# A change to a kernel

A Trainium2 kernel in Tile. Each change is traced through the code before it is run; then its result is given, and at the end why.

## The inputs

From the reference program:

~~~python
kernel_name = 'mk_decoder_preln_d1_seqx_r2_3ebc81'
~~~

The reference program's inputs, by name, type and shape:

~~~text
x: float32 [4, 2048, 512]
ctx_1024: float32 [4, 77, 512]
L0_attn_log_dt: float32 [64]
L0_attn_log_Lambda_real: float32 [64]
L0_attn_Lambda_imag: float32 [64]
L0_attn_V: complex64 [64, 64]
L0_attn_Vinv: complex64 [64, 64]
L0_xattn_Wq: float32 [512, 512]
L0_xattn_Wk: float32 [512, 512]
L0_xattn_Wv: float32 [512, 512]
L0_xattn_Wo: float32 [512, 512]
L0_ffn_W_exp: float32 [512, 2048]
L0_ffn_b_exp: float32 [2048]
L0_ffn_up_weights: float32 [11, 1024, 2, 2]
L0_ffn_up_bias: float32 [2048]
L0_ffn_down_weights: float32 [11, 1024, 2, 2]
L0_ffn_W_con: float32 [2048, 512]
L0_ffn_b_con: float32 [512]
L0_ffn_down_bias: float32 [512]
~~~

## The kernel

This version passes the check below.

~~~python
import math
from contextlib import ExitStack
import numpy as np
import concourse.bass as bass
import concourse.tile as tile
from concourse import mybir
from concourse.masks import make_identity
from concourse._compat import with_exitstack
F32 = mybir.dt.float32
I32 = mybir.dt.int32
AF = mybir.ActivationFunctionType
ALU = mybir.AluOpType
AX = mybir.AxisListType
P = 128
T, B, D = 4, 2048, 512
NS = 64
NK, NH, DH = 77, 16, 32
HID = 2048
NC = D // P
NB = HID // P
NU = B // P
HC = D + 1
LOW = 7
HIGH = 4
LN_EPS = 1e-5
MAGIC = 12582912.0
def _f32(v):
    return float(np.float32(v))
def _split(v, bits, n):
    out = []
    for _ in range(n - 1):
        m, e = math.frexp(v)
        s = math.ldexp(math.trunc(m * 2.0 ** bits), e - bits)
        out.append(s)
        v -= s
    return out + [_f32(v)]
def _exp(nc, pool, out, x, n):
    k = pool.tile([NS, n], F32, tag=f"exp_k{n}", name="exp_k")
    r = pool.tile([NS, n], F32, tag=f"exp_r{n}", name="exp_r")
    p = pool.tile([NS, n], F32, tag=f"exp_p{n}", name="exp_p")
    ki = pool.tile([NS, n], I32, tag=f"exp_i{n}", name="exp_i")
    nc.vector.tensor_scalar(k, x, 1.0 / math.log(2.0), MAGIC, ALU.mult, ALU.add)
    nc.vector.tensor_scalar(k, k, -MAGIC, None, ALU.add)
    nc.vector.tensor_scalar(k, k, -126.0, 127.0, ALU.max, ALU.min)
    hi, lo = _split(math.log(2.0), 12, 2)
    nc.vector.scalar_tensor_tensor(r, k, -hi, x, ALU.mult, ALU.add)
    nc.vector.scalar_tensor_tensor(r, k, -lo, r, ALU.mult, ALU.add)
    nc.vector.tensor_scalar(p, r, 1.0 / math.factorial(8), None, ALU.mult)
    for i in range(7, 0, -1):
        nc.vector.scalar_tensor_tensor(p, p, 1.0 / math.factorial(i), r, ALU.add, ALU.mult)
    nc.vector.tensor_scalar(k, k, 127.0, 8388608.0, ALU.add, ALU.mult)
    nc.vector.tensor_copy(ki, k)
    nc.vector.scalar_tensor_tensor(out, p, 1.0, ki.bitcast(F32), ALU.add, ALU.mult)
def _recurrence_taps(nc, pool, psum, ssm_vec, ssm_vt, ssm_vinv, gt):
    vec = pool.tile([NS, 3], F32, name="vec")
    vt = pool.tile([NS, 3, NS], F32, name="vt")
    pz = pool.tile([NS, 2, 2 * NS], F32, tag="pz", bufs=2, name="pz")
    nc.sync.dma_start(out=vec, in_=ssm_vec)
    nc.sync.dma_start(out=vt[:, 0:2, :], in_=ssm_vt)
    nc.sync.dma_start(out=pz, in_=ssm_vinv)
    e = pool.tile([NS, 2], F32, name="e")
    _exp(nc, pool, e, vec[:, 0:2], 2)
    dt = e[:, 0:1]
    th = pool.tile([NS, 2], F32, name="th")
    nc.vector.tensor_tensor(th[:, 0:1], e[:, 1:2], dt, ALU.mult)
    nc.vector.tensor_scalar(th[:, 0:1], th[:, 0:1], -1.0, None, ALU.mult)
    nc.vector.tensor_tensor(th[:, 1:2], vec[:, 2:3], dt, ALU.mult)
    mag = pool.tile([NS, 1], F32, name="mag")
    _exp(nc, pool, mag, th[:, 0:1], 1)
    k = pool.tile([NS, 1], F32, name="k")
    r = pool.tile([NS, 2], F32, name="r")
    nc.vector.tensor_scalar(k, th[:, 1:2], 0.5 / math.pi, MAGIC, ALU.mult, ALU.add)
    nc.vector.tensor_scalar(k, k, -MAGIC, None, ALU.add)
    prev = th[:, 1:2]
    for c in _split(2.0 * math.pi, 8, 5):
        nc.vector.scalar_tensor_tensor(r[:, 0:1], k, -c, prev, ALU.mult, ALU.add)
        prev = r[:, 0:1]
    nc.vector.tensor_scalar(r[:, 0:1], r[:, 0:1], -3.1415925, 3.1415925, ALU.max, ALU.min)
    nc.vector.tensor_scalar(r[:, 1:2], r[:, 0:1], 0.5, None, ALU.mult)
    sn = pool.tile([NS, 2], F32, name="sn")
    nc.scalar.activation(sn, r, AF.Sin)
    az = pool.tile([NS, 2], F32, name="az")
    nc.vector.tensor_tensor(az[:, 0:1], sn[:, 1:2], sn[:, 1:2], ALU.mult)
    nc.vector.tensor_scalar(az[:, 0:1], az[:, 0:1], -2.0, 1.0, ALU.mult, ALU.add)
    nc.vector.tensor_tensor(az[:, 0:1], az[:, 0:1], mag, ALU.mult)
    nc.vector.tensor_tensor(az[:, 1:2], sn[:, 0:1], mag, ALU.mult)
    nc.vector.tensor_scalar(vt[:, 2, :], vt[:, 1, :], -1.0, None, ALU.mult)
    nc.vector.tensor_scalar(pz, pz, dt, None, ALU.mult)
    nc.gpsimd.memset(gt, 0.0)
    for j in range(T):
        ps = psum.tile([P, 512], F32, tag="f", name="ps_g")
        nc.tensor.matmul(ps[:, 0:NS], lhsT=pz[:, 0, :], rhs=vt[:, 0, :], start=True, stop=False)
        nc.tensor.matmul(ps[:, 0:NS], lhsT=pz[:, 1, :], rhs=vt[:, 2, :], start=False, stop=True)
        for h in range(2):
            q = slice(h * NS, (h + 1) * NS)
            nc.vector.tensor_scalar(gt[q, j, q], ps[q, 0:NS], 2.0, None, ALU.mult)
        if j == T - 1:
            break
        rr = psum.tile([P, 512], F32, tag="f", name="ps_rr")[0:NS, 0 : 2 * NS]
        ri = psum.tile([P, 512], F32, tag="f", name="ps_ri")[0:NS, 0 : 2 * NS]
        nc.tensor.matmul(rr, lhsT=vt[:, 0, :], rhs=pz[:, 0, :], start=True, stop=False)
        nc.tensor.matmul(rr, lhsT=vt[:, 2, :], rhs=pz[:, 1, :], start=False, stop=True)
        nc.tensor.matmul(ri, lhsT=vt[:, 0, :], rhs=pz[:, 1, :], start=True, stop=False)
        nc.tensor.matmul(ri, lhsT=vt[:, 1, :], rhs=pz[:, 0, :], start=False, stop=True)
        nxt = pool.tile([NS, 2, 2 * NS], F32, tag="pz", bufs=2, name="pz_next")
        ti = pool.tile([NS, 2, 2 * NS], F32, tag="ti", name="ti")
        nc.vector.tensor_scalar(ti[:, 0, :], ri, az[:, 1:2], None, ALU.mult)
        nc.vector.scalar_tensor_tensor(nxt[:, 0, :], rr, az[:, 0:1], ti[:, 0, :], ALU.mult, ALU.subtract)
        nc.vector.tensor_scalar(ti[:, 1, :], rr, az[:, 1:2], None, ALU.mult)
        nc.vector.scalar_tensor_tensor(nxt[:, 1, :], ri, az[:, 0:1], ti[:, 1, :], ALU.mult, ALU.add)
        pz = nxt
def _keys_values(nc, psum, ctx_t, wk_t, wv_t, kbd, vsb, room):
    wk = room[:, 0, :].rearrange("p (c e) -> p c e", c=NC)
    wv = room[:, 1, :].rearrange("p (c e) -> p c e", c=NC)
    ct = room[:, 2, 0 : NC * T * NK].rearrange("p (c k) -> p c k", c=NC)
    nc.sync.dma_start(out=ct, in_=ctx_t.rearrange("(c p) k -> p c k", p=P))
    nc.sync.dma_start(out=wk, in_=wk_t.rearrange("(c p) e -> p c e", p=P))
    nc.sync.dma_start(out=wv, in_=wv_t.rearrange("(c p) e -> p c e", p=P))
    nc.gpsimd.memset(kbd, 0.0)
    for g in range(NC):
        ps = psum.tile([P, 512], F32, tag="h", name="ps_k")
        for c in range(NC):
            nc.tensor.matmul(ps[:, 0 : T * NK], lhsT=wk[:, c, g * P : (g + 1) * P], rhs=ct[:, c, :],
                             start=c == 0, stop=c == NC - 1)
        for j in range(4):
            q = slice(j * DH, (j + 1) * DH)
            nc.vector.tensor_copy(kbd[q, :, g, j * NK : (j + 1) * NK],
                                  ps[q, 0 : T * NK].rearrange("p (b k) -> p b k", b=T))
    for b in range(T):
        ps = psum.tile([P, 512], F32, tag="h", name="ps_v")
        for c in range(NC):
            nc.tensor.matmul(ps[0:NK, :], lhsT=ct[:, c, b * NK : (b + 1) * NK], rhs=wv[:, c, :],
                             start=c == 0, stop=c == NC - 1)
        nc.scalar.copy(vsb[:, b, :], ps[0:NK, :])
def _low_products(nc, low, transposed):
    e, off = low[:, 0 : 2 * NB], 2 * NB
    for s in range(1, LOW):
        n = 2 ** s
        w = low[:, off : off + NB * 2 * n]
        off += NB * 2 * n
        if transposed:
            v, old = w.rearrange("p (x c) -> p x c", c=2), e.unsqueeze(2).to_broadcast([P, NB * n, 2])
        else:
            v = w.rearrange("p (b r x) -> p b r x", b=NB, r=2)
            old = e.rearrange("p (b x) -> p b x", b=NB).unsqueeze(2).to_broadcast([P, NB, 2, n])
        nc.gpsimd.tensor_tensor(v, v, old, ALU.mult)
        e = w
    return e.rearrange("p (b x) -> p b x", b=NB)
def _high_products(nc, pool, high, by_end):
    e = None
    for q in range(HIGH):
        n = 2 ** q
        h = NB // (2 * n)
        new = pool.tile([P, NB, 2 * n], F32, tag=f"hp{q}", name=f"hp{q}")
        if by_end and q == HIGH - 1:
            v = new.rearrange("p (t l) (h f g) -> p h f g t l", h=h, f=2, t=2)
        else:
            v = new.rearrange("p (h f g) (t l) -> p h f g t l", h=h, f=2, t=2)
        for f in range(2):
            for to in range(2):
                c = high[:, q, :, 2 * to + f].rearrange("p (h l) -> p h l", h=h)
                if q == 0:
                    nc.gpsimd.tensor_copy(v[:, :, f, 0, to, :], c)
                    continue
                old = e.rearrange("p (h f g) l -> p h f g l", h=h, f=2)
                for i in range(h):
                    nc.gpsimd.tensor_tensor(v[:, i, f, :, to, :], old[:, i, f],
                                            c[:, i, :].unsqueeze(1).to_broadcast([P, n, n]), ALU.mult)
        e = new
    return e
def _regrouped(nc, pool, scratch, e, name):
    nc.sync.dma_start(out=scratch.rearrange("(b j) k -> j b k", j=P), in_=e)
    out = pool.tile([P, NB, NB], F32, tag="hp", bufs=2, name=name)
    nc.sync.dma_start(out=out, in_=scratch.rearrange("(p m) k -> p m k", m=NB))
    return out
def _prepare(nc, pool, banks, dram, ident, wexp_t, up_low, up_high, up_bias, dn_low, dn_high, wcon, wup, wdn, bias):
    sub = P // NB
    rows = dram.tile([HID, D], F32, name="rows_up")
    rows_dn = dram.tile([HID, D], F32, name="rows_dn")
    brow = dram.tile([2, HID], F32, name="brow")
    hscr = [dram.tile([HID, NB], F32, name=f"hscr{i}") for i in range(2)]
    t = wdn
    mask = pool.tile([P, sub], F32, name="mask")
    nc.vector.tensor_reduce(mask, ident.rearrange("p (b i) -> p i b", i=sub), AX.X, ALU.add)
    def evict(i, out, ps):
        if i % 2:
            nc.scalar.copy(out, ps)
        else:
            nc.vector.tensor_copy(out, ps)
    def diagonal(hp, m):
        bd = pool.tile([P, NB, sub], F32, tag="bd", bufs=3, name="bd")
        nc.gpsimd.tensor_tensor(bd, hp[:, m, :].unsqueeze(2).to_broadcast([P, NB, sub]),
                                mask.unsqueeze(1).to_broadcast([P, NB, sub]), ALU.mult)
        return bd.rearrange("p b i -> p (b i)")
    low = pool.tile([P, NB * 2 * (P - 1)], F32, tag="lowc", name="low_up")
    high = pool.tile([P, HIGH, NB // 2, 4], F32, tag="highc", bufs=2, name="high_up")
    ub = pool.tile([P, NB], F32, name="ub")
    b1 = pool.tile([P, NB], F32, name="b1")
    b2 = pool.tile([P, NB], F32, name="b2")
    nc.sync.dma_start(out=low, in_=up_low)
    nc.sync.dma_start(out=high, in_=up_high)
    nc.sync.dma_start(out=ub, in_=up_bias)
    src = wexp_t.rearrange("(b p) d -> p b d", p=P)
    nc.sync.dma_start(out=b1, in_=src[:, :, D])
    for i in range(4):
        nc.sync.dma_start(out=t[:, 4 * i : 4 * i + 4, :], in_=src[:, 4 * i : 4 * i + 4, 0:D])
    yield
    e = _low_products(nc, low, False)
    hp = _regrouped(nc, pool, hscr[0], _high_products(nc, pool, high, False), "hp_up")
    yield
    pb = banks()
    for b in range(NB):
        ps = banks()
        nc.tensor.matmul(ps, lhsT=e[:, b, :], rhs=t[:, b, :], start=True, stop=True)
        nc.tensor.matmul(pb[:, b : b + 1], lhsT=e[:, b, :], rhs=b1[:, b : b + 1], start=True, stop=True)
        evict(b, t[:, b, :], ps)
        nc.sync.dma_start(out=rows[b * P : (b + 1) * P, :], in_=t[:, b, :])
        if b % 4 == 3:
            yield
    nc.vector.tensor_copy(b1, pb[:, 0:NB])
    nc.sync.dma_start(out=brow[0, :].rearrange("(b p) -> p b", p=P), in_=b1)
    nc.sync.dma_start(out=b2, in_=brow[0, :].rearrange("(p m) -> p m", m=NB))
    back = rows.rearrange("(p m) d -> p m d", m=NB)
    for i in range(4):
        nc.sync.dma_start(out=t[:, 4 * i : 4 * i + 4, :], in_=back[:, 4 * i : 4 * i + 4, :])
    high = pool.tile([P, HIGH, NB // 2, 4], F32, tag="highc", bufs=2, name="high_dn")
    nc.sync.dma_start(out=high, in_=dn_high)
    yield
    hp_dn = _regrouped(nc, pool, hscr[1], _high_products(nc, pool, high, True), "hp_dn")
    low = pool.tile([P, NB * 2 * (P - 1)], F32, tag="lowc", name="low_dn")
    nc.sync.dma_start(out=low, in_=dn_low)
    e = _low_products(nc, low, True)
    yield
    pb = banks()
    for m in range(NB):
        bd = diagonal(hp, m)
        ps = banks().rearrange("p (c k) -> p c k", c=NC)
        for c in range(NC):
            nc.tensor.matmul(ps[:, c, :], lhsT=t[:, m, c * P : (c + 1) * P], rhs=bd, start=True, stop=True)
        nc.tensor.matmul(pb[:, m : m + 1], lhsT=bd, rhs=b2[:, m : m + 1], start=True, stop=True)
        evict(m, wup.rearrange("p c (k m) -> p m c k", m=NB)[:, m], ps)
        if m % 4 == 3:
            yield
    nc.vector.tensor_copy(b2, pb[:, 0:NB])
    nc.sync.dma_start(out=brow[1, :].rearrange("(p m) -> p m", m=NB), in_=b2)
    nc.sync.dma_start(out=b1, in_=brow[1, :].rearrange("(b p) -> p b", p=P))
    nc.vector.tensor_tensor(bias, b1, ub, ALU.add)
    src = wcon.rearrange("(p m) d -> p m d", m=NB)
    for i in range(4):
        nc.sync.dma_start(out=t[:, 4 * i : 4 * i + 4, :], in_=src[:, 4 * i : 4 * i + 4, :])
    yield
    for m in range(NB):
        ps = banks()
        nc.tensor.matmul(ps, lhsT=diagonal(hp_dn, m), rhs=t[:, m, :], start=True, stop=True)
        evict(m, t[:, m, :], ps)
        nc.sync.dma_start(out=rows_dn.rearrange("(p m) d -> p m d", m=NB)[:, m, :], in_=t[:, m, :])
        if m % 4 == 3:
            yield
    src = rows_dn.rearrange("(b p) d -> p b d", p=P)
    for i in range(4):
        nc.sync.dma_start(out=t[:, 4 * i : 4 * i + 4, :], in_=src[:, 4 * i : 4 * i + 4, :])
    yield
    for b in range(NB):
        ps = banks()
        nc.tensor.matmul(ps, lhsT=e[:, b, :], rhs=t[:, b, :], start=True, stop=True)
        evict(b, wdn[:, b, :], ps)
        if b % 4 == 3:
            yield
@with_exitstack
def kernel_body(ctx: ExitStack, tc: tile.TileContext, x, ctx_t, ssm_vec, ssm_vt, ssm_vinv, wq_t, wk_t, wv_t,
                        wo_t, wexp_t, up_low, up_high, up_bias, dn_low, dn_high, wcon, b_con, down_bias, out):
    nc = tc.nc
    const = ctx.enter_context(tc.tile_pool(name="const", bufs=1))
    xpool = ctx.enter_context(tc.tile_pool(name="x", bufs=2))
    work = ctx.enter_context(tc.tile_pool(name="work", bufs=2))
    small = ctx.enter_context(tc.tile_pool(name="small", bufs=2))
    dram = ctx.enter_context(tc.tile_pool(name="dram", bufs=1, space=bass.MemoryType.DRAM))
    psum = ctx.enter_context(tc.tile_pool(name="psum", bufs=2, space=bass.MemoryType.PSUM))
    psum_y = ctx.enter_context(tc.tile_pool(name="psum_y", bufs=1, space=bass.MemoryType.PSUM))
    ident = const.tile([P, P], F32, name="ident")
    gt = const.tile([P, T, P], F32, name="gt")
    kbd = const.tile([P, T, NC, 4 * NK], F32, name="kbd")
    vsb = const.tile([NK, T, D], F32, name="vsb")
    wq = const.tile([P, NC, D], F32, name="wq")
    wo = const.tile([P, NC, D], F32, name="wo")
    wup = const.tile([P, NC, HID], F32, name="wup")
    wdn = const.tile([P, NB, D], F32, name="wdn")
    hbias = const.tile([P, NB], F32, name="hbias")
    ybias = const.tile([P, D], F32, name="ybias")
    make_identity(nc, ident)
    def load_x(u):
        xt = xpool.tile([P, T, D], F32, tag="xt", name=f"xt{u}")
        nc.sync.dma_start(out=xt, in_=x[:, u * P : (u + 1) * P, :].rearrange("t p d -> p t d"))
        return xt
    def norm_stats(xt):
        st = small.tile([P, T, 6], F32, tag="st", name="st")
        mv = small.tile([P, T, 2], F32, tag="mv", name="mv")
        for t in range(T):
            nc.vector.bn_stats(st[:, t, :], xt[:, t, :])
            nc.vector.bn_aggr(mv[:, t, :], st[:, t, :])
        v = small.tile([P, T], F32, tag="v", name="v")
        vi = small.tile([P, T], I32, tag="vi", name="vi")
        y = small.tile([P, T], F32, tag="y", name="y")
        w = small.tile([P, T], F32, tag="w", name="w")
        nc.vector.tensor_scalar(v, mv[:, :, 1], LN_EPS, None, ALU.add)
        nc.vector.tensor_scalar(vi, v.bitcast(I32), 1, None, ALU.logical_shift_right)
        nc.vector.tensor_scalar(y.bitcast(I32), vi, -1.0, 1597463007.0, ALU.mult, ALU.add)
        nc.vector.tensor_scalar(v, v, -0.5, None, ALU.mult)
        for _ in range(3):
            nc.vector.tensor_tensor(w, y, v, ALU.mult)
            nc.vector.tensor_tensor(w, w, y, ALU.mult)
            nc.vector.scalar_tensor_tensor(y, w, 1.5, y, ALU.add, ALU.mult)
        return mv, y
    def norm_step(xt, mv, y, t, xnt):
        xn = work.tile([P, D], F32, tag="xn", name="xn")
        nc.vector.tensor_scalar(xn, xt[:, t, :], mv[:, t, 0:1], y[:, t : t + 1], ALU.subtract, ALU.mult)
        ps = psum.tile([P, NC, P], F32, tag="f", name="ps_t")
        for c in range(NC):
            nc.tensor.transpose(ps[:, c, :], xn[:, c * P : (c + 1) * P], ident)
        nc.scalar.copy(xnt[:, :, t, :], ps)
    def normed(xt, res):
        mv, y = norm_stats(xt)
        xnt = work.tile([P, NC, T, P], F32, tag="xnt", bufs=2, name="xnt")
        for t in range(T):
            norm_step(xt, mv, y, t, xnt)
            yield
        res.append(xnt)
    def front(u, xt, res):
        got = []
        yield from normed(xt, got)
        xnt = got.pop()
        for c in range(NC):
            ps = psum.tile([P, T, P], F32, tag="f", name="ps_s")
            for s in range(T):
                nc.tensor.matmul(ps[:, s:T, :], lhsT=xnt[:, c, s, :], rhs=gt[:, 0 : T - s, :],
                                 start=s == 0, stop=s == T - 1)
            xc = xt[:, :, c * P : (c + 1) * P]
            nc.vector.tensor_tensor(xc, ps, xc, ALU.add)
            yield
        yield from normed(xt, got)
        xnt = got.pop()
        qt = work.tile([P, NC, T, P], F32, tag="qt", bufs=1, name="qt")
        for g in range(NC):
            ps = psum.tile([P, T, P], F32, tag="f", name="ps_q")
            for c in range(NC):
                nc.tensor.matmul(ps, lhsT=wq[:, c, g * P : (g + 1) * P], rhs=xnt[:, c, :, :],
                                 start=c == 0, stop=c == NC - 1)
            nc.scalar.copy(qt[:, g, :, :], ps)
            yield
        probs = [None] * T
        for t in range(T + 1):
            if t < T:
                pr = work.tile([P, NH, NK], F32, tag="pr", name="pr")
                for g in range(NC):
                    ps = psum.tile([P, 512], F32, tag="f", name="ps_sc")
                    nc.tensor.matmul(ps[:, 0 : 4 * NK], lhsT=qt[:, g, t, :], rhs=kbd[:, t, g, :], start=True, stop=True)
                    sc = ps[:, 0 : 4 * NK].rearrange("p (j k) -> p j k", j=4)
                    mx = small.tile([P, 4], F32, tag="mx", bufs=4, name="mx")
                    pg = pr[:, 4 * g : 4 * g + 4, :]
                    nc.vector.tensor_reduce(mx, sc, AX.X, ALU.max)
                    nc.vector.tensor_tensor(pg, sc, mx.unsqueeze(2).to_broadcast([P, 4, NK]), ALU.subtract)
                    nc.scalar.activation(pg, pg, AF.Exp, scale=1.0 / math.sqrt(DH))
                sm = small.tile([P, NH], F32, tag="sm", name="sm")
                nc.vector.tensor_reduce(sm, pr, AX.X, ALU.add)
                nc.vector.reciprocal(sm, sm)
                nc.gpsimd.tensor_tensor(pr, pr, sm.unsqueeze(2).to_broadcast([P, NH, NK]), ALU.mult)
                probs[t] = pr
                yield
            if t == 0:
                continue
            pr, tt = probs[t - 1], t - 1
            po = psum.tile([P, NC, P], F32, tag="f", name="ps_o")
            for g in range(NC):
                pt_ps = psum.tile([P, 4, P], F32, tag="f", name="ps_pt")
                for j in range(4):
                    nc.tensor.transpose(pt_ps[0:NK, j, :], pr[:, 4 * g + j, :], ident)
                pt = work.tile([NK, 4, P], F32, tag="pt", bufs=3, name="pt")
                if g % 2:
                    nc.scalar.copy(pt, pt_ps[0:NK])
                else:
                    nc.vector.tensor_copy(pt, pt_ps[0:NK])
                for j in range(4):
                    h = 4 * g + j
                    nc.tensor.matmul(po[j * DH : (j + 1) * DH, g, :], lhsT=vsb[:, tt, h * DH : (h + 1) * DH],
                                     rhs=pt[:, j, :], start=True, stop=True, tile_position=(0, j * DH))
            ot = work.tile([P, NC, P], F32, tag="ot", name="ot")
            nc.vector.tensor_copy(ot, po)
            yield
            ps = psum.tile([P, D], F32, tag="f", name="ps_w")
            for g in range(NC):
                nc.tensor.matmul(ps, lhsT=ot[:, g, :], rhs=wo[:, g, :], start=g == 0, stop=g == NC - 1)
            nc.vector.tensor_tensor(xt[:, tt, :], ps, xt[:, tt, :], ALU.add)
            yield
        yield from normed(xt, got)
        nc.gpsimd.tensor_tensor(xt, xt, ybias.unsqueeze(1).to_broadcast([P, T, D]), ALU.add)
        res.append((u, xt, got.pop()))
    def feed_forward(u, xt, xnt, other):
        acc = [psum_y.tile([P, D], F32, tag=f"y{t}", name=f"ps_y{t}") for t in range(T)]
        def down(b, ht):
            for t in range(T):
                nc.tensor.matmul(acc[t], lhsT=ht[:, t, :], rhs=wdn[:, b, :], start=b == 0, stop=b == NB - 1)
        ht = None
        for b in range(NB):
            ps = psum.tile([P, T, P], F32, tag="h", name="ps_h")
            for c in range(NC):
                nc.tensor.matmul(ps, lhsT=wup[:, c, b * P : (b + 1) * P], rhs=xnt[:, c, :, :],
                                 start=c == 0, stop=c == NC - 1)
            if ht is not None:
                down(b - 1, ht)
            ht = ffn.tile([P, T, P], F32, tag="ht", bufs=3, name="ht")
            nc.scalar.activation(ht, ps, AF.Gelu, bias=hbias[:, b : b + 1])
            for _ in range(2):
                next(other, None)
        down(NB - 1, ht)
        for t in range(T):
            yo = ffn.tile([P, D], F32, tag="yo", name="yo")
            nc.vector.tensor_tensor(yo, acc[t], xt[:, t, :], ALU.add)
            nc.sync.dma_start(out=out[t, u * P : (u + 1) * P, :], in_=yo)
        for _ in other:
            pass
    turn = [0]
    def banks():
        turn[0] = (turn[0] + 1) % (T + 2)
        if turn[0] < T:
            return psum_y.tile([P, D], F32, tag=f"y{turn[0]}", name="ps_p")
        return psum.tile([P, D], F32, tag="h", name="ps_p")
    xts = {0: load_x(0)}
    ready = []
    with tc.tile_pool(name="prep", bufs=1) as pool:
        _recurrence_taps(nc, pool, psum, ssm_vec, ssm_vt, ssm_vinv, gt)
        prep = _prepare(nc, pool, banks, dram, ident, wexp_t, up_low, up_high, up_bias, dn_low, dn_high, wcon,
                        wup, wdn, hbias)
        next(prep)
        _keys_values(nc, psum, ctx_t, wk_t, wv_t, kbd, vsb, wup)
        nc.sync.dma_start(out=wq, in_=wq_t.rearrange("(c p) e -> p c e", p=P))
        nc.sync.dma_start(out=wo, in_=wo_t.rearrange("(c p) e -> p c e", p=P))
        db = pool.tile([P, D], F32, name="db")
        nc.sync.dma_start(out=ybias, in_=b_con.partition_broadcast(P))
        nc.sync.dma_start(out=db, in_=down_bias.partition_broadcast(P))
        nc.gpsimd.tensor_tensor(ybias, ybias, db, ALU.add)
        xts[1] = load_x(1)
        first = front(0, xts.pop(0), ready)
        for _ in prep:
            next(first, None)
        for _ in first:
            pass
    ffn = ctx.enter_context(tc.tile_pool(name="ffn", bufs=2))
    for u in range(NU):
        other = front(u + 1, xts.pop(u + 1), ready) if u + 1 < NU else iter(())
        feed_forward(*ready.pop(0), other)
        if u + 2 < NU:
            xts[u + 2] = load_x(u + 2)
def _low_coefs(w, transposed):
    part = np.arange(P)
    out = []
    order = range(LOW - 1, -1, -1) if transposed else range(LOW)
    for s in order:
        n = 2 ** s
        ws = w[s].reshape(NB, P // (2 * n), n, 2, 2)
        bit = (part >> s) & 1
        if transposed:
            got = ws[:, :, part & (n - 1)]
            got = got[:, :, part, bit]
            got = got.transpose(2, 0, 1, 3)
        else:
            got = ws[:, part >> (s + 1)]
            got = got.transpose(1, 4, 0, 3, 2)[part, bit]
        out.append(got.reshape(P, -1))
    return np.ascontiguousarray(np.concatenate(out, axis=1))
def _high_coefs(w):
    return np.ascontiguousarray(w[LOW:].reshape(HIGH, NB // 2, P, 4).transpose(2, 0, 1, 3))
def _layout(i):
    i = {k: np.asarray(v) for k, v in i.items()}
    v = np.ascontiguousarray(i["L0_attn_V"]).view(np.float32).reshape(NS, NS, 2)
    vinv = np.ascontiguousarray(i["L0_attn_Vinv"]).view(np.float32).reshape(NS, NS, 2).transpose(0, 2, 1)
    up, dn = i["L0_ffn_up_weights"], i["L0_ffn_down_weights"]
    arrays = {
        "x": i["x"],
        "ctx_t": i["ctx_1024"].transpose(2, 0, 1).reshape(D, T * NK),
        "ssm_vec": np.stack([i["L0_attn_log_dt"], i["L0_attn_log_Lambda_real"], i["L0_attn_Lambda_imag"]], axis=1),
        "ssm_vt": v.transpose(1, 2, 0),
        "ssm_vinv": np.concatenate([vinv, vinv], axis=2),
        "wq_t": i["L0_xattn_Wq"].T,
        "wk_t": i["L0_xattn_Wk"].T,
        "wv_t": i["L0_xattn_Wv"].T,
        "wo_t": i["L0_xattn_Wo"].T,
        "wexp_t": np.concatenate([i["L0_ffn_W_exp"].T, i["L0_ffn_b_exp"][:, None]], axis=1),
        "up_low": _low_coefs(up, False),
        "up_high": _high_coefs(up),
        "up_bias": i["L0_ffn_up_bias"].reshape(NB, P).T,
        "dn_low": _low_coefs(dn, True),
        "dn_high": _high_coefs(dn),
        "wcon": i["L0_ffn_W_con"],
        "b_con": i["L0_ffn_b_con"],
        "down_bias": i["L0_ffn_down_bias"],
    }
    return {k: np.ascontiguousarray(a) for k, a in arrays.items()}
def kernel(**inputs):
    import concourse.bacc as _bacc
    from concourse.bass_utils import run_bass_kernel_spmd as _run
    nc = _bacc.Bacc("TRN2", target_bir_lowering=False, num_devices=1)
    arrays, args = {}, []
    for name, a in _layout(inputs).items():
        arrays[f"in_{name}"] = a
        args.append(nc.dram_tensor(f"in_{name}", a.shape, mybir.dt.from_np(a.dtype), kind="ExternalInput").ap())
    args.append(nc.dram_tensor("out_0", (T, B, D), F32, kind="ExternalOutput").ap())
    with tile.TileContext(nc) as tc:
        kernel_body(tc, *args)
    r = _run(nc, [arrays], core_ids=[0])
    return r.results[0]["out_0"]
~~~

## The check

Each version is built for the chip and then run in the instruction-level simulator with its race detector on. The run must end, and the outputs must be finite and agree with the reference within bounds. A version can fail by a data race, a semaphore race, a deadlock, NaN or inf, wrong values, a read of memory that it has not written, or a refusal by the build. The simulator fills memory that was never written with NaN and refuses most reads of bytes that still belong to an earlier tile. Tile gives a tile its slot at its first write; tiles of one tag take their slots in the order in which the code first writes them, while other ready work may be reordered; a deadlock over slots is found when the kernel is built.

## Change 1, to the kernel above

~~~diff
--- before.py
+++ after.py
@@ -92,8 +92,9 @@
         nc.tensor.matmul(ps[:, 0:NS], lhsT=pz[:, 0, :], rhs=vt[:, 0, :], start=True, stop=False)
         nc.tensor.matmul(ps[:, 0:NS], lhsT=pz[:, 1, :], rhs=vt[:, 2, :], start=False, stop=True)
         for h in range(2):
-            q = slice(h * NS, (h + 1) * NS)
-            nc.vector.tensor_scalar(gt[q, j, q], ps[q, 0:NS], 2.0, None, ALU.mult)
+            if j + h < T:
+                q = slice(h * NS, (h + 1) * NS)
+                nc.vector.tensor_scalar(gt[q, j + h, :], ps[q, 0:NS], 2.0, None, ALU.mult)
         if j == T - 1:
             break
         rr = psum.tile([P, 512], F32, tag="f", name="ps_rr")[0:NS, 0 : 2 * NS]
@@ -188,7 +189,7 @@
         else:
             nc.vector.tensor_copy(out, ps)
     def diagonal(hp, m):
-        bd = pool.tile([P, NB, sub], F32, tag="bd", bufs=3, name="bd")
+        bd = pool.tile([P, NB, sub], F32, tag="bd", bufs=2, name="bd")
         nc.gpsimd.tensor_tensor(bd, hp[:, m, :].unsqueeze(2).to_broadcast([P, NB, sub]),
                                 mask.unsqueeze(1).to_broadcast([P, NB, sub]), ALU.mult)
         return bd.rearrange("p b i -> p (b i)")
@@ -278,7 +279,7 @@
     psum = ctx.enter_context(tc.tile_pool(name="psum", bufs=2, space=bass.MemoryType.PSUM))
     psum_y = ctx.enter_context(tc.tile_pool(name="psum_y", bufs=1, space=bass.MemoryType.PSUM))
     ident = const.tile([P, P], F32, name="ident")
-    gt = const.tile([P, T, P], F32, name="gt")
+    gt = const.tile([P, T, NS], F32, name="gt")
     kbd = const.tile([P, T, NC, 4 * NK], F32, name="kbd")
     vsb = const.tile([NK, T, D], F32, name="vsb")
     wq = const.tile([P, NC, D], F32, name="wq")
@@ -325,15 +326,33 @@
             norm_step(xt, mv, y, t, xnt)
             yield
         res.append(xnt)
+    def normed_pairs(xt, res):
+        mv, y = norm_stats(xt)
+        xpt = work.tile([P, T // 2, D // NS, P], F32, tag="xnt", bufs=2, name="xpt")
+        for i in range(T // 2):
+            xn = work.tile([P, D // NS, 2, NS], F32, tag="xp", name="xp")
+            for k in range(2):
+                t = 2 * i + k
+                nc.vector.tensor_scalar(xn[:, :, k, :], xt[:, t, :].rearrange("p (f n) -> p f n", n=NS),
+                                        mv[:, t, 0:1], y[:, t : t + 1], ALU.subtract, ALU.mult)
+            for h in range(2):
+                ps = psum.tile([P, NC, P], F32, tag="f", name="ps_t")
+                for f in range(NC):
+                    nc.tensor.transpose(ps[:, f, :], xn[:, NC * h + f, :, :].rearrange("p k n -> p (k n)"), ident)
+                nc.scalar.copy(xpt[:, i, NC * h : NC * h + NC, :], ps)
+            yield
+            yield
+        res.append(xpt)
     def front(u, xt, res):
         got = []
-        yield from normed(xt, got)
-        xnt = got.pop()
+        yield from normed_pairs(xt, got)
+        xpt = got.pop()
         for c in range(NC):
             ps = psum.tile([P, T, P], F32, tag="f", name="ps_s")
-            for s in range(T):
-                nc.tensor.matmul(ps[:, s:T, :], lhsT=xnt[:, c, s, :], rhs=gt[:, 0 : T - s, :],
-                                 start=s == 0, stop=s == T - 1)
+            for f in range(P // NS):
+                for i in range(T // 2):
+                    nc.tensor.matmul(ps[:, 2 * i : T, f * NS : (f + 1) * NS], lhsT=xpt[:, i, c * (P // NS) + f, :],
+                                     rhs=gt[:, 0 : T - 2 * i, :], start=i == 0, stop=i == T // 2 - 1)
             xc = xt[:, :, c * P : (c + 1) * P]
             nc.vector.tensor_tensor(xc, ps, xc, ALU.add)
             yield
@@ -374,7 +393,7 @@
                 pt_ps = psum.tile([P, 4, P], F32, tag="f", name="ps_pt")
                 for j in range(4):
                     nc.tensor.transpose(pt_ps[0:NK, j, :], pr[:, 4 * g + j, :], ident)
-                pt = work.tile([NK, 4, P], F32, tag="pt", bufs=3, name="pt")
+                pt = work.tile([NK, 4, P], F32, tag="pt", name="pt")
                 if g % 2:
                     nc.scalar.copy(pt, pt_ps[0:NK])
                 else:
@@ -434,7 +453,7 @@
         _keys_values(nc, psum, ctx_t, wk_t, wv_t, kbd, vsb, wup)
         nc.sync.dma_start(out=wq, in_=wq_t.rearrange("(c p) e -> p c e", p=P))
         nc.sync.dma_start(out=wo, in_=wo_t.rearrange("(c p) e -> p c e", p=P))
-        db = pool.tile([P, D], F32, name="db")
+        db = wup[:, 3, 0:D]
         nc.sync.dma_start(out=ybias, in_=b_con.partition_broadcast(P))
         nc.sync.dma_start(out=db, in_=down_bias.partition_broadcast(P))
         nc.gpsimd.tensor_tensor(ybias, ybias, db, ALU.add)
~~~

### Trace

1. Hunks in order.
- a. `_recurrence_taps`: the write becomes `gt[q, j + h, :]`, guarded by `j + h < T`.
- b. Tag "bd": bufs 3 to 2.
- c. `gt`: [128, 4, 128] to [128, 4, 64].
- d. New `normed_pairs`: `xpt` [128, 2, 8, 128] under tag "xnt", `xn` [128, 8, 2, 64] under new tag "xp" (2 bufs), PSUM tag "f".
- e. `front`: the `ps_s` matmuls loop over f and i, with `start=i == 0`, `stop=i == 1`.
- f. Tag "pt": bufs 3 to the pool's 2.
- g. `db` becomes `wup[:, 3, 0:D]`.

2. Hunks a and c: is all of `gt` written? `nc.gpsimd.memset(gt, 0.0)` covers it. Both halves of `ps` hold the same tap G_j, since `ssm_vinv` is `concatenate([vinv, vinv], axis=2)` and `pz_next` keeps both column halves alike. j=0 writes gt[0:64, 0] = G0 and gt[64:128, 1] = G0. j=2 writes gt[0:64, 2] = G2 and gt[64:128, 3] = G2. j=3 writes gt[0:64, 3] = G3 and skips h=1. So gt[64:128, 0] stays 0, the top half holds G_m and the bottom half G_(m-1). Shapes are [64, 64] on both sides, on equal partitions.

3. Hunk d, indices. `xn[:, f, k, :]` holds time 2i+k, features f·64..f·64+63. `xn[:, NC*h + f, :, :]` merged as `(k n)` is 128 contiguous columns. After the transpose, partition k·64+n of `xpt[:, i, F, :]` holds time 2i+k, feature F·64+n. h=0 fills F 0..3 and h=1 fills F 4..7, for i=0 and 1: all of `xpt` is written. It is 2·8·128·4 = 8192 B, the same as `xnt` at 4·4·128·4. The two yields per i give 4, as `normed` gave. The four transposes in one bank accumulate nothing.

4. Hunk e, the sum as intended. For i, output time 2i+m receives x_(2i)·G_m + x_(2i+1)·G_(m-1). Time 0: x0G0. Time 1: x0G1 + x1G0. Time 2: i=0 gives x0G2 + x1G1, i=1 gives x2G0 + 0. Time 3: x0G3 + x1G2, then x2G1 + x3G0. This is the old causal sum. `lhsT` index c·2+f runs 0..7, and output column c·128 + f·64 + n matches feature F·64+n. `rhs` is [128, 4, 64] for i=0 and [128, 2, 64] for i=1, matching `ps[:, 0:4, 64 cols]` and `ps[:, 2:4, 64 cols]`.

5. Hunk e, the written-bits. Two groups now share one bank; does the second start spoil the first? The Trainium skill, PSUM — Partial Sum Buffer, states that a start clears the bits of the whole bank on the written quadrants but not the data, that a strided output sets bits only on its own columns, and warns that two groups open at once cannot both start. Order: f=0,i=0 starts, writes columns t·128+0..63; f=0,i=1 adds on t=2,3 (columns 256..319, 384..447), bits set. f=1,i=0 starts, clears all bits, writes t·128+64..127; f=1,i=1 adds on 320..383 and 448..511, just set. f is the outer loop, so group 0 is complete before group 1 starts, and the same page says matmuls start and complete in program order. Group 0's data stay readable. All 512 columns are written before `tensor_tensor(xc, ps, xc, ALU.add)`.

6. Tag "xnt" slots. Each front takes three tiles in 2 slots. front(0): xpt slot A, second tile slot B, third waits for xpt's release, which follows the `ps_s` matmuls. front(1), inside `feed_forward(0)`: the third tile of front(0) holds A until b=15. xpt takes B, freed after `ps_q` of front(0). The second tile takes B again once the `ps_s` matmuls of xpt end; those precede it in the code. The third takes B after `ps_q`. At most two are live, so no cycle. Tag "xp": one tile per i, read by eight transposes that precede the next write.

7. Hunk b. Each `bd` is written on GpSimd and read by at most five matmuls of the same m. `bd` for m+2 waits on matmuls of m, which need only `banks()` slots freed by earlier evictions. No cycle with 2 slots.

8. Hunk f. `pt` for g is read by four matmuls into `po`. `po` holds one "f" slot, `pt_ps` cycles through the other. g=2's copy waits for g=0's matmuls, which need only `pt` of g=0 and `po`. The wait resolves.

9. Hunk g. `_keys_values` uses `room[:, 0]`, `room[:, 1]`, `room[:, 2]`; row 3 is free. `dma_start(out=db, ...)` writes `wup[:, 3, 0:512]` before the GpSimd add reads it. The first `evict(m, wup.rearrange(...)[:, m], ps)` is traced later, after `next(prep)`, in `for _ in prep`. It overwrites c=3 as a write after read on the same tile, which Tile orders; the add depends only on two DMAs. The 16 evictions rewrite all of row 3 before `feed_forward` reads it.

10. Space, in bytes per partition, since the shavings show a tight budget.
- const: ident 512, gt 1024, kbd 19712, vsb/wq/wo 24576, wup/wdn 65536, hbias 64, ybias 2048 = 113472.
- x: 16384.
- work: xn 4096, xnt 16384, xp 2·4096 = 8192, qt 8192, pr 2·4928 = 9856, pt 4096, ot 4096 = 54912.
- small: about 1000.
- prep: vt 768, pz 2048, ti 1024, mask 32, low 16256, high 2·512 = 1024, hp0..3 1920, hp 2048, bd 1024, small tiles about 700 = about 26850.
- Total about 212600.
Net change: +8192 − 1024 − 2048 − 512 − 2048 = +2560, so the passing version stood near 210050. The Trainium skill, SBUF — State Buffer, gives about 208 KiB usable, 212992 B. The margin is about 400 B.

11. The two estimates of step 10 decide this, so they are redone with each tile rounded to 32 B. small, per buf: st 96, mv 32, v/vi/y/w 128, sm 64 = 320, doubled 640, plus mx 4·32 = 768. prep small tiles: vec, e, th, mag, k, r, sn, az 256; eight exp tags 256; ub, b1, b2 192 = 704. prep = 26144 + 704 = 26848. Total 113472 + 16384 + 54912 + 768 + 26848 = 212384, about 400 B under about 212,800. The skill gives the limit as approximate, and the allocator's exact rounding and reserve are not among the printed lines. In the `ffn` phase, ht 6144 + yo 4096 replace prep, far below.

12. Weighing. Values, written-bits, slots and the `db` alias all close. The one open risk is SBUF space in the prep phase, where the printed sizes fit by about 400 B; a refusal would come first if a larger reserve applied. The riskiest new access is the second `start` in the `ps_s` bank, closed by `for f in range(P // NS)` standing outside the i loop. The forecast is a pass, with a build refusal for space as the alternative.

Verdict before the run: it passes the check (chance of passing: 66 in 100).

### Result

The version deadlocked.

~~~text
DeadlockException: Deadlock detected!
Tile xt2_2104 (needed by I-2105, InstDMACopy from kernel.py::294) is waiting for a slot of tag 'xt' of pool 'x' (bufs=2); all of that tag's slots are held by xt0_89, xt1_311.
Tile ps_p_625 (needed by I-626, InstMatmult from kernel.py::240) is waiting for a slot of tag 'y0' of pool 'psum_y' (bufs=1); all of that tag's slots are held by ps_p_571.
Tile bd_730 (needed by I-731, InstTensorTensor from kernel.py::193) is waiting for a slot of tag 'bd' (without tag= or offset=, a tile's tag is its name) of pool 'prep' (bufs=2); all of that tag's slots are held by bd_623, bd_713.
If the tiles on a line above must be live at the same time, raise bufs= for their tag or give some of them another tag.
  line 526, in kernel: with tile.TileContext(nc) as tc:
~~~

## Trying a fix

The line for tag 'y0' shows `ps_p_625` waiting on `ps_p_571`. The line for 'bd' shows `bd_730` waiting on `bd_623` and `bd_713`. The first `pb` and 16 `ps` make 17 `banks()` calls, so the second `pb` is call 18, turn 0, tag y0. It is held until `tensor_copy(b2, pb[:, 0:NB])`, after all 16 `bd`. Then m=5 and m=11 also draw y0, so their `bd` stay held; m=12 has no slot under `bufs=2`, although `pb` needs its column. Three slots left one for m=12 to 15. Step 7 missed that `pb` outlives the rotation. The wait for `xt2` likely only follows. A repair must keep `pb` out of a one-slot tag. Tag "h" has two slots, and this costs no SBUF, which a third `bd` would. The first `pb` escaped only by reordering and is mended too.

~~~diff
--- before.py
+++ after.py
@@ -210,5 +210,5 @@
     hp = _regrouped(nc, pool, hscr[0], _high_products(nc, pool, high, False), "hp_up")
     yield
-    pb = banks()
+    pb = banks(True)
     for b in range(NB):
         ps = banks()
@@ -233,5 +233,5 @@
     e = _low_products(nc, low, True)
     yield
-    pb = banks()
+    pb = banks(True)
     for m in range(NB):
         bd = diagonal(hp, m)
@@ -439,5 +439,7 @@
             pass
     turn = [0]
-    def banks():
+    def banks(held=False):
+        if held:
+            return psum.tile([P, D], F32, tag="h", name="ps_p")
         turn[0] = (turn[0] + 1) % (T + 2)
         if turn[0] < T:
~~~

With `pb` in one "h" slot, the temporary tiles keep y0 to y3 and the other "h" slot, each freed by its own eviction. Every `bd` is then released without waiting for the end of `pb`, so two slots suffice. The two `pb` do not overlap, and `_keys_values` frees its "h" tiles by itself. PSUM and SBUF totals do not change. The remaining risk is another fault that the deadlock hid. Chance of passing: 87 in 100.

The patched version passed the check.

The run confirms that the version builds and passes with two "bd" and two "pt" slots; it was not run on a chip. The patch cures the fault and keeps the whole change. It gives up an overlap: while a `pb` lives, the `ps` tiles of "h" share one slot. The new place of the first `pb` was not tested alone. "A repair must keep `pb` out of a one-slot tag" is too strong: `bufs=3` on "bd" stood in the passing kernel.

## Why change 1 failed

The rule comes from the code and the check's statement: a tile holds its slot until its last use, and tiles of one tag are first written in code order. So a tile held over a whole loop must not wait, through another tag, on tiles that wait for the slot it holds. Before the change the same clash on "y0" stood in the kernel. The third "bd" slot protected it, with none to spare: two were pinned and one served the trips that `pb` still needed.

On a chip. The build stops while the instructions are being ordered, so no program exists and nothing reaches a chip.

The trace in hindsight. Step 7 went wrong: "`bd` for m+2 waits on matmuls of m, which need only `banks()` slots freed by earlier evictions." It took every bank of the rotation as freed inside the loop and never ran `turn` by hand. The last reader of `pb` stands after the loop.

Step 12's claim that slots "all close" is therefore false. Its open risk, space, was not the fault: the patch changes no SBUF tile, so the patched version keeps the 212384 B counted in step 11, and it was built. Step 8's two slots for "pt" held in that run too.

To carry over. When `bufs` of a tag is lowered, find for each reader of that tag the other slots it waits on, and run any rotating bank allocator by hand to see whether a tile held across the whole loop shares a tag with tiles inside it and leaves them no slot of that tag. Count the tiles pinned by such waits and add one for the trips that must still pass.
